# A change to a kernel

A Trainium2 kernel in raw Bass. Each change is traced through the code before it is run; then its result is given, and at the end why.

## The inputs

From the reference program:

~~~python
kernel_name = 'mk_xattn_ffn_d1_seqx_r4_38bf6c'
~~~

The reference program's inputs, by name, type and shape:

~~~text
x: float32 [4, 1024, 256]
ctx_1024: float32 [4, 154, 256]
L0_xattn_Wq: float32 [256, 256]
L0_xattn_Wk: float32 [256, 256]
L0_xattn_Wv: float32 [256, 256]
L0_xattn_Wp: float32 [256, 256]
L0_xattn_bp: float32 [256]
L0_xattn_ln_g: float32 [16]
L0_xattn_ln_b: float32 [16]
L0_ffn_W_gate_router: float32 [256, 8]
L0_ffn_expert_bias: float32 [8]
L0_ffn_Wg: float32 [8, 256, 192]
L0_ffn_Wu: float32 [8, 256, 192]
L0_ffn_Wd: float32 [8, 192, 256]
L0_ffn_Wg_s: float32 [256, 192]
L0_ffn_Wu_s: float32 [256, 192]
L0_ffn_Wd_s: float32 [192, 256]
~~~

## The kernel

This version passes the check below. Parts that the changes do not touch are left out, as marked.

~~~python
from contextlib import ExitStack
import concourse.bass as bass
from concourse import mybir
from concourse.bass import ds
import numpy as np
F32 = mybir.dt.float32
F16 = mybir.dt.float16
I32 = mybir.dt.int32
ALU = mybir.AluOpType
ACT = mybir.ActivationFunctionType
AX = mybir.AxisListType.X
P = 128
B, N, D = 4, 1024, 256
# ... lines 14 to 16 left out
G = H // GH
GW = GH * HD
KT = B + 1
R_ = M - P
CH = GH + 1
TT = 2
QH = 512
NB = B * N // QH
UNITS = NB * G
PIECES = B * N // (TT * P)
EARLY = 3
LATE = PIECES - 2
TILES = B * N // P
E, F = 8, 192
# ... lines 31 to 36 stand in the diff
GUARD = 64.0
NOWHERE = B * N
SPARE = (SLOTS - 2 * TILES) * P
QUADS = TILES // 4
PARTS = 4
PT = TILES // PARTS
PP = PIECES // PARTS
REGION = B * N + P
NOROW = E * REGION
ROWS = NOROW + SPARE
BIG = 1e30
BASE = 16
def quads(eng, tiles, body):
    body(0)
# ... lines 51 to 56 stand in the diff
          gate_c, x2_cols, sorted_rows, out):
    ctx = ExitStack()
    with ctx:
        def sb(name, shape, dt=F32):
            return ctx.enter_context(nc.sbuf_tensor(name, shape, dt))
        def ps(name, shape, dt=F32):
            return ctx.enter_context(nc.psum_tensor(name, shape, dt))
        def sem(name):
            return ctx.enter_context(nc.semaphore(name))
        def views(memory, *shapes):
            at, out_ = 0, []
            for shape in shapes:
                n_ = int(np.prod(shape))
                v_ = memory[:, at:at + n_]
                if len(shape) == 2:
                    v_ = v_.rearrange("p (a b) -> p a b", a=shape[0])
                if len(shape) == 3:
                    v_ = v_.rearrange("p (a b c) -> p a b c", a=shape[0], b=shape[1])
                out_.append(v_)
                at += n_
            return out_
# ... lines 78 to 88 left out
        X1 = sb("X1", [P, TILES, D])
        XR = sb("XR", [P, TILES, ROW])
        LGT = sb("LGT", [P, PP // 2, P])
        X2T = sb("X2T", [P, 2, TT * D])
        experts = sb("experts", [P, KC * E * 2 * F + FC * E * D])
        attn = sb("attn", [P, 2 * CH * QH + 3 * G * QH // 2])
        scores_in = sb("scores_in", [P, 2 * G * KT * P // 2 + 2 * B * G * P // 2])
        VS = sb("VS", [P, B, H, 2 * HD])
        VR = sb("VR", [P, B, G, GW])
        ON = sb("ON", [P, 2, 2 * HD])
        OR_ = sb("OR", [P, GH, HD])
        bias = sb("bias", [P, KT, H])
        biasR = sb("biasR", [P, B, G])
        guard = sb("guard", [P, 4])
        x_in = sb("x_in", [P, 2, KC, TT * P])
        OTT = sb("OTT", [P, 3, QH])
        rec = sb("rec", [P, 2, QH])
# ... lines 106 to 112 stand in the diff
        nq = sb("nq", [P, TT, G, GH, HD])
        qs = sb("qs", [P, TT, G, GH, 2, HD], F16)
        ostat = sb("ostat", [P, TT, 6])
        omv = sb("omv", [P, TT, 2])
        oln = sb("oln", [P, TT])
        orr = sb("orr", [P, TT])
        late_mv = sb("late_mv", [P, PIECES - LATE, TT, 2])
        late_r = sb("late_r", [P, PIECES - LATE, TT])
        pmem = attn[:, 0:2 * CH * QH]
        Pb = pmem.rearrange("p (a c n) -> p a c n", a=2, c=CH)
        qT = attn[:, 2 * CH * QH:].bitcast(F16).rearrange("p (a g n) -> p a g n", a=3, g=G)
        k_words = 2 * G * KT * P // 2
        KT_ = scores_in[:, 0:k_words].bitcast(F16).rearrange("p (l g n) -> p l g n", l=2, g=G)
        KR = scores_in[:, k_words:].bitcast(F16).rearrange("p (l g b n) -> p l g b n", l=2, g=G, b=B)
        scr = experts[:, :]
        khat_f, ktmp_f, kbias_f, khl_f, cen, wq_raw, wkv_sb, kss, kln, kr, gco = views(
            scr, (KT * D,), (KT * D,), (KT * D,), (2 * KT * D,), (KC, D), (KC, D), (KC, 2 * D), (KT * H,), (KT * H,), (KT * H,), (4, HD))
        khat, ktmp, kbias = (a.rearrange("p (r d) -> p r d", d=HD) for a in (khat_f, ktmp_f, kbias_f))
        khl = khl_f.bitcast(F16).rearrange("p (l t h a d) -> p l t h a d", l=2, t=KT, h=H, a=2)
# ... lines 132 to 142 stand in the diff
        gate = gate.bitcast(I32)
        spare_at = spare_at.bitcast(I32)
        xs_col, hs0, hs1, gs0, gs1 = views(scores_in[:, :], (2, 4, D), (2, 4, P), (2, 2, P), (4, P), (4, P))
        x_col, act_g, h_in, h_col = views(scores_in[:, :], (4, D), (4, F), (2, F), (4, D))
        x_row, y_out = views(VS[:, :, :, :].rearrange("p b h d -> p (b h d)"), (4, ROW), (4, D)) if False else (
            views(VS[:, :, :, :].rearrange("p b h d -> p (b h d)"), (4, ROW))[0], VR[:, :, :, :].rearrange("p b g d -> p (b g) d").rearrange(
                "p (k q) d -> p k (q d)", k=4))
        bankS = ps("bankS", [P, GH, 512])
        bankV = ps("bankV", [P, 512])
        bankD = ps("bankD", [P, 512])
        bankQ = ps("bankQ", [P, 512])
# ... lines 154 to 222 left out
        r_based = sem("r_based")
        spares = sem("spares")
        aside_n = {e_.engine: sem(f"aside{n_}") for n_, e_ in enumerate((nc.sync, nc.scalar, nc.vector, nc.gpsimd))}
# ... lines 226 to 244 left out
        f_ld = {k: [sem(f"{k}_ld{i}") for i in range(2)] for k in kinds_}
        f_xt, f_xc, f_gu, f_si, f_h, f_ht, f_hc, f_y, f_yd = (
            {k: sem(f"{k}_{n_}") for k in kinds_} for n_ in ("xt", "xc", "gu", "si", "h", "ht", "hc", "y", "yd"))
        e_dst = sem("e_dst")
        e_chain = sem("e_chain")
        y_st = [sem(f"y_st{i}") for i in range(4)]
# ... lines 251 to 256 left out
        def row_bank(h):
            return (bankV[:, :], bankD[:, :])[h]
# ... lines 259 to 273 left out
        def _(sp):
# ... lines 275 to 289 left out
            for b, (t0, t1) in enumerate(((EARLY * TT, 16), (16, TILES))):
                sp.dma_start(X1[:, t0:t1, :], x_t[:, t0:t1]).then_inc(x_rows[b + 1], 16)
            for dst, src in ((tri, tri_c[0]), (ones, tri_c[1]), (ebias, e_bias.partition_broadcast(P)), (rev, rev_c), (region, reg_c), (carry, reg_c),
                             (tokens, tok_c)):
# ... lines 294 to 322 left out
            def spare_rows(e):
                at = sp.value_load(spare_at[0:1, e:e + 1], min_val=0, max_val=NOROW - P)
                sp.dma_start(sorted_rows.rearrange("s p r -> (s p) r")[ds(at, P), :], fill_c[0]).then_inc(spare_in, 16)
# ... lines 326 to 333 left out
            for dst, src in ((tstart, tst_c), (gates_at, gate_c)):
# ... lines 335 to 346 left out
            for e in range(E):
                spare_rows(e)
            for a in range(QUADS - 3, QUADS):
                set_out(a)
            sp.wait_ge(spare_in, 16 * E)
            for i in range(4):
                sp.wait_ge(scat[i], 16 * (2 * TILES // 4))
            sp.wait_ge(routed, 1)
            sp.wait_ge(nowhere_set, 16)
            def load_rows(a):
                for h in range(2):
                    if not isinstance(a, int) or a >= 1:
# ... lines 359 to 370 stand in the diff
                pool.dma_start(early_x[n], xT.rearrange("(k p) t -> p k t", p=P)[:, :, 256 * n:256 * (n + 1)]).then_inc(x_early[n], 16)
            def load(n):
                pool.wait_ge(u_ready, 1 if n == EARLY + 1 else n - 1)
                pool.dma_start(x_in[:, n % 2, :, :], xT.rearrange("(k p) t -> p k t", p=P)[:, :, 256 * n:256 * (n + 1)]).then_inc(x_ld[n % 2], 16)
            for a_ in range(2):
                for c in range(2):
                    pool.memset(ON[:, a_, c * HD:(c + 1) * HD], float(a_ == c))
            pool.memset(KR[:, :, :, :, :], 0.0)
            pool.memset(VS[:, :, :, :], 0.0).then_inc(v_zero, 1)
            load(EARLY + 1)
            load(EARLY)
            pool.wait_ge(k_norm, 1)
            pool.wait_ge(k_co, 1)
            pool.tensor_tensor(kbias, khat, gco[:, 1, :].unsqueeze(1).to_broadcast([P, KT * H, HD]), ALU.mult).then_inc(k_bp, 1)
            pool.wait_ge(k_fin, 1)
            keys_h = ktmp.rearrange("p (t h) d -> p t h d", t=KT)
            for a_ in range(2):
                pool.wait_ge(k_hl, a_ + 1)
                last = pool.tensor_tensor(khl[:, 1, :, :, a_, :], keys_h, khl[:, 0, :, :, a_, :], ALU.subtract)
# ... lines 390 to 392 left out
            for j in range(GH):
                for b in range(B):
                    if j + b > 0:
                        pool.wait_ge(b_rem, B * j + b)
                    pool.tensor_copy(biasR[32 * j:32 * j + 32, b, :].unsqueeze(2),
# ... lines 398 to 410 left out
            def biased(m):
                pool.wait_ge(qv_ready, m + 1)
                pool.tensor_tensor(X1[:, TT * m:TT * m + TT], X1[:, TT * m:TT * m + TT],
                                   bp_sb[:, :].unsqueeze(1).to_broadcast([P, TT, D]), ALU.add).then_inc(bias_done, 1)
# ... lines 415 to 418 left out
            for i in range(4):
                at = SPARE // 4 * i
                pool.dma_start(out[B * N + at:B * N + at + SPARE // 4].rearrange("(a p) d -> a p d", p=P), fill_c[2 * i:2 * i + 2, :, 0:D]).then_inc(y_st[i], 16)
# ... lines 422 to 429 left out
            def scattered(c, j):
                t, k = PT * c + j // 2, j % 2
                scatter(XR[:, t, :], pos[:, k, t:t + 1])
# ... lines 433 to 445 left out
            for j in range(2 * PT):
# ... lines 447 to 450 left out
            for j in range(2 * PT):
                if j % 4 == 0:
                    landed()
                scattered(2, j)
            pool.wait_ge(placed, 4)
            pool.wait_ge(x2_ready, LATE)
            pool.wait_ge(l_x2, len(late))
            for j in range(2 * PT):
                if j % 4 == 0:
                    landed()
                scattered(3, j)
            pool.wait_ge(out_set, 16 * QUADS)
# ... lines 463 to 469 stand in the diff
                for k in range(min(i, 2)):
                    landed = pool.value_load(gate[0:1, k, i:i + 1], min_val=BASE, max_val=BASE + 4 * SLOTS)
                    pool.wait_ge(y_st[(i - 1 - k) % 4], landed)
                    aside(pool)
                pool.indirect_dma_start(out, bass.IndirectOffsetOnAxis(ap=dest[:, i:i + 1], axis=0), y_out[:, i % 4], None,
                                        bounds_check=B * N + SPARE - 1, oob_is_err=True, compute_op=ALU.add).then_inc(y_st[i % 4], 16)
        @block.scalar
        def _(act):
            act.preload_act_table_set("natural_log_exp_and_others")
            def square(n):
# ... lines 480 to 490 left out
            def high(n):
# ... lines 492 to 494 left out
                act.activation(qs[:, :, :, :, 0, :].rearrange("p t g j d -> p (t g j) d"),
                               nq[:, :, :, :, :].rearrange("p t g j d -> p (t g j) d"), ACT.Copy).then_inc(q_hi, 1)
            def columns_out(n):
                act.wait_ge(qt_ready, n + 1)
                act.activation(qT[:, (n // 2) % 3, :, 256 * (n % 2):256 * (n % 2) + 256],
                               q_bank(n).bitcast(F16).rearrange("p (g t) -> p g t", g=G), ACT.Copy).then_inc(q_done, 1)
            def turned(i):
                hl, g = halves[i]
                act.wait_ge(kt_rd, i + 1)
                act.activation(KT_[:, hl, g, :], turn_bank[i % 3].bitcast(F16)[:, 0:KT * P], ACT.Copy).then_inc(kt_act, 1)
            def value_rows(b2):
# ... lines 506 to 509 left out
                for a_ in range(2):
                    act.activation(dst[:, :, :, a_, a_ * HD:(a_ + 1) * HD], src[:, :, :, a_, :], ACT.Copy).then_inc(v_rows, 1)
# ... lines 512 to 525 left out
            for a_ in range(2):
                act.activation(khl[:, 0, :, :, a_, :], keys_h, ACT.Copy).then_inc(k_hl, 1)
# ... lines 528 to 568 left out
            def out_columns(m):
# ... lines 570 to 572 left out
                act.activation(X2T[:, m % 2, :], bankR[:, :], ACT.Copy).then_inc(x2t_sb, 1)
            def logit_exps(c):
# ... lines 575 to 577 left out
                rows = (bankR if c < PARTS - 1 else bankD)[:, 0:PT * 32].rearrange("p (t e) -> p t e", e=32)
                act.activation(ex, rows[:, :, 0:E], ACT.Exp, scale=-1.0).then_inc(r_exp, 1)
# ... lines 580 to 620 left out
                shared_first(a)
                shared_second(a)
            out_root(LATE - 1)
            denominators(UNITS - 2)
            shared_first(0)
            out_columns(LATE - 1)
            act.preload_act_table_set("natural_log_exp_and_others")
            for k, m in enumerate(late):
                act.wait_ge(l_ov, k + 1)
                act.activation(late_r[:, k], late_mv[:, k, :, 1], ACT.Ln).then_inc(l_ln, 1)
                act.wait_ge(l_ln, k + 1)
# ... lines 632 to 643 stand in the diff
                        act.activation(act_g[:, k], gate_bank(k)[:, 0:F], ACT.Silu).then_inc(f_si[kind], 1)
                    if more(a, tiles):
                        columns(a + 1)
                return gates
            for k, m in enumerate(late):
                act.wait_ge(l_xt, k + 1)
                act.wait_ge(x2t_st[k], 16 * (LATE // 2))
                act.activation(X2T[:, k, :], late_bank[k], ACT.Copy).then_inc(l_xs, 1)
            shared_second(0)
            shared(1)
            logit_exps(PARTS - 1)
            for a in range(2, QUADS):
                shared(a)
            columns(0)
            quads(act, SLOTS, ffn("e", SLOTS))
        @block.tensor
        def _(pe):
            def times_two(bank, width, columns, weights):
                for t in range(TT):
                    for k in range(KC):
                        last = pe.matmul(bank[:, t * width:(t + 1) * width], columns(t, k), weights[:, k, :], start=(k == 0), stop=(k == KC - 1))
# ... lines 665 to 670 left out
            def values(b2):
                if b2 >= 3:
                    pe.wait_ge(v_rows, 2)
                for b in range(2):
                    for k in range(KC):
                        at = (2 * b2 + b + (1 if b2 >= 2 else 0)) * P
                        last = pe.matmul(value_bank[b2 % 3][:, b * D:(b + 1) * D], c_x[:, k, at:at + P],
# ... lines 678 to 765 left out
            def weighted(u):
# ... lines 767 to 771 left out
                at = [(GW * (u % 2) + 32 * c, GW * (1 - u % 2) + 32 * c) for c in range(2)]
                ones_r = OR_[:, :, :].rearrange("p j d -> p (j d)")
                for a_ in range(2):
                    for c, (v_at, d_at) in enumerate(at):
                        pe.matmul(bankV[v_at:v_at + 32, :], VS[:, b, GH * g + 2 * c + a_, :], Pb[:, u % 2, 2 * c + a_, :], start=(a_ == 0), stop=False)
                    for c, (v_at, d_at) in enumerate(at):
                        pe.matmul(bankD[d_at:d_at + 32, :], ON[:, a_, :], Pb[:, u % 2, 2 * c + a_, :], start=(a_ == 0), stop=False)
                for c, (v_at, d_at) in enumerate(at):
                    pe.matmul(bankV[v_at:v_at + 32, :], VR[:, b, g, 32 * c:32 * c + 32], Pb[:, u % 2, GH, :], start=False, stop=True)
                for c, (v_at, d_at) in enumerate(at):
# ... lines 782 to 800 left out
            def counts(c, bank):
# ... lines 802 to 804 left out
                pe.matmul(bank[:, TT * E:TT * E + E], tri, total, start=True, stop=True)
                pe.matmul(bank[:, TT * E + E:TT * E + 2 * E], ones, total, start=True, stop=True).then_inc(r_sum, 1)
# ... lines 807 to 816 left out
            for n in range(NB):
                for g in range(G):
# ... lines 819 to 831 left out
                    else:
                        m = 2 * n - 2 + g // 2
                        if m >= 0:
# ... lines 835 to 837 left out
                            else:
# ... lines 839 to 841 left out
                                if c >= 1 and step == 2:
                                    pe.wait_ge(r_based, c)
# ... lines 844 to 858 left out
            def shared_down(a):
# ... lines 860 to 863 left out
                half = P // 2
                for t in range(2):
                    for r, bank in enumerate(banks):
                        pe.matmul(bank[:, t * D:(t + 1) * D], hs0[:, a % 2, 2 * r + t], wds_sb[:, 0, :], start=True, stop=False)
                    for r, bank in enumerate(banks):
                        rows = slice(half * r, half * r + half)
# ... lines 870 to 882 left out
                pe.wait_ge(l_x2, k + 1)
                turn_two(late_bank[k], XR[:, TT * m:TT * m + TT]).then_inc(l_xt, 1)
            shared_up(1, 1)
            pe.wait_ge(l_xs, 2)
            logits(late_bank[0]).then_inc(l_lg, 1)
            shared_down(0)
            shared_up(1, 2)
            pe.wait_ge(l_done, 1)
            logit_rows(late_bank[1])
            pe.wait_ge(o_done, LATE // 2)
            counts(2, bankR)
# ... lines 894 to 901 stand in the diff
            def ffn(kind, tiles):
                def four(a):
                    def up(k, e_):
                        if k % 2 == 0:
                            pe.wait_ge(f_xc["e"], 2 * a + (k // 2 + 1))
                        for c in range(KC):
                            rhs = wgu_sb[:, c, ds(e_, 1), :].rearrange("p o f -> p (o f)")
                            last = pe.matmul(gate_bank(k)[:, 0:2 * F], x_col[:, k, c * P:(c + 1) * P], rhs, start=(c == 0), stop=(c == KC - 1))
                        last.then_inc(f_gu[kind], 1)
                    def turn(k):
                        pe.wait_ge(f_h[kind], 4 * a + (k + 1))
                        for c in range(FC):
                            last = pe.transpose((bankQ, bankR)[k % 2][0:FP, c * P:(c + 1) * P], h_in[:, k % 2, c * FP:(c + 1) * FP], id32[:, :])
                        last.then_inc(f_ht[kind], 1)
                    def down(k, e_):
                        pe.wait_ge(f_hc[kind], 4 * a + (k + 1))
                        if k >= 2 or not isinstance(a, int) or a >= 1:
                            pe.wait_ge(f_yd[kind], 4 * a + (k - 1))
                        for c in range(FC):
                            rhs = wd_sb[0:FP, c, ds(e_, 1), :].rearrange("p o d -> p (o d)")
# ... lines 922 to 931 stand in the diff
                        if k >= 2:
# ... lines 933 to 943 stand in the diff
                shared_up(a, 1)
                if a == PARTS - 1:
                    counts(PARTS - 1, late_bank[0])
                shared_down(a - 1)
                shared_up(a, 2)
            for a in range(2, QUADS):
                shared(a)
            shared_down(QUADS - 1)
            pe.wait_ge(w_in, 16 * (KC + FC))
            pe.wait_ge(routed, 1)
            transposes(0, 0)
            transposes(0, 1)
            quads(pe, SLOTS, ffn("e", SLOTS))
        @block.vector
        def _(dve):
            link_n = [0]
            def link(ins):
                link_n[0] += 1
                ins.then_inc(pre, 1)
                dve.wait_ge(pre, link_n[0])
            each = lambda a, r: a.unsqueeze(1).to_broadcast([P, r, HD])
            dve.wait_ge(kv_in, 16 * 2)
            v = wkv_sb[:, :, 0:D].rearrange("p k (h d) -> p k h d", d=HD)
            link(dve.tensor_reduce(hmean[:, :, 0, :], v, AX, ALU.add))
            link(dve.tensor_scalar(hmean[:, :, 0, :], hmean[:, :, 0, :], 1.0 / HD, None, ALU.mult))
            for k in range(KC):
                last = dve.tensor_tensor(v[:, k], v[:, k], hmean[:, k, 0, :].unsqueeze(2).to_broadcast([P, H, HD]), ALU.subtract)
# ... lines 971 to 973 left out
            link(dve.tensor_reduce(hmean[:, :, 1, :], v, AX, ALU.add))
            link(dve.tensor_scalar(hmean[:, :, 1, :], hmean[:, :, 1, :], 1.0 / HD, None, ALU.mult))
            for k in range(KC):
                last = dve.tensor_tensor(wq_sb[:, k, :].rearrange("p (h d) -> p h d", d=HD), v[:, k],
                                         hmean[:, k, 1, :].unsqueeze(2).to_broadcast([P, H, HD]), ALU.subtract)
            last.then_inc(w_h, 1)
            dve.wait_ge(g_in, 16 * 4)
            link(dve.tensor_scalar(gco[:, 0:2, :], gb[:, :, :], SCALE, None, ALU.mult))
            link(dve.tensor_tensor(gco[:, 1, :], gco[:, 1, :], gb[:, 0, :], ALU.mult))
            dve.tensor_tensor(gco[:, 0, :], gco[:, 0, :], gb[:, 0, :], ALU.mult)
            link(dve.tensor_tensor(gco[:, 2, :], gb[:, 1, :], gb[:, 1, :], ALU.mult))
            link(dve.tensor_reduce(gco[:, 3, 0:1], gco[:, 2, :], AX, ALU.add))
            dve.tensor_scalar(gco[:, 3, 1:2], gco[:, 3, 0:1], SCALE, None, ALU.mult).then_inc(k_co, 1)
            dve.tensor_copy(OR_[:, :, :], own_sb[:, :].unsqueeze(2).to_broadcast([P, GH, HD]))
            def stats(t0, tiles):
                for t in range(tiles):
                    last = dve.bn_stats(xstat[:, t, :], X1[:, t0 + t, :])
                link(last)
                for t in range(tiles):
                    last = dve.bn_aggr(xmv[:, t, :], xstat[:, t, :])
                link(last)
                link(dve.tensor_scalar(qeps[:, 0:tiles], xmv[:, 0:tiles, 1], EPS, EPS, ALU.add, ALU.mult))
            def spreads(n, at):
# ... lines 997 to 999 left out
                link(dve.tensor_reduce(qss[:, n % 2], squares(n).rearrange("p (h d) -> p h d", d=HD), AX, ALU.add))
                for t in range(TT):
                    last = dve.tensor_scalar(qss[:, n % 2, t * H:(t + 1) * H], qss[:, n % 2, t * H:(t + 1) * H], 1.0 / HD,
                                             qeps[:, at + t:at + t + 1], ALU.mult, ALU.add)
                last.then_inc(qv_ready, 1)
            def queries(n):
# ... lines 1006 to 1009 left out
                dve.tensor_tensor(nq_h, q_bank(n).rearrange("p (h d) -> p h d", d=HD),
                                  qr[:, n % 2].unsqueeze(2).to_broadcast([P, TT * H, HD]), ALU.mult).then_inc(nq_ready, 1)
                hi, lo = (qs[:, :, :, :, l, :].rearrange("p t g j d -> p (t g j) d") for l in range(2))
                dve.wait_ge(q_hi, n + 1)
                dve.tensor_tensor(lo, nq_h, hi, ALU.subtract).then_inc(qs_ready, 1)
# ... lines 1015 to 1018 left out
            def value_rest(b2):
                dve.wait_ge(v_rd, b2 + 3)
                for b in range(2):
                    dve.tensor_tensor(VR[:, 2 * b2 + b].rearrange("p g (j d) -> p g j d", d=HD),
                                      value_bank[(b2 + 2) % 3][:, b * D:(b + 1) * D].rearrange("p (g j d) -> p g j d", g=G, d=HD),
                                      own_sb[:, :].unsqueeze(1).unsqueeze(3).to_broadcast([P, G, GH, HD]), ALU.mult).then_inc(v_rest, 1)
            dve.wait_ge(k_sq, 1)
            link(dve.tensor_reduce(kss, ktmp, AX, ALU.add))
            dve.tensor_scalar(kss, kss, 1.0 / HD, EPS, ALU.mult, ALU.add).then_inc(k_ss, 1)
# ... lines 1028 to 1030 left out
            dve.tensor_tensor(khat, key_bank.rearrange("p (r d) -> p r d", d=HD), kr.unsqueeze(2).to_broadcast([P, KT * H, HD]), ALU.mult) \
# ... lines 1032 to 1034 left out
            link(dve.tensor_tensor(ktmp, khat, each(gco[:, 0, :], KT * H), ALU.mult))
# ... lines 1036 to 1040 left out
            link(dve.tensor_reduce(bias_f, kbias, AX, ALU.add))
# ... lines 1042 to 1049 left out
            link(dve.tensor_reduce(kss, khat, AX, ALU.add))
            dve.tensor_scalar(kss, kss, float(HD), 1e-30, ALU.mult, ALU.add).then_inc(gu_in, 1)
# ... lines 1052 to 1057 left out
            dve.tensor_reduce(guard[:, 0:1], kr, AX, ALU.max).then_inc(k_u, 1)
            queries(2)
            dve.wait_ge(u_all, 1)
            link(dve.tensor_scalar(guard[:, 2:3], guard[:, 1:2], -1.0, GUARD, ALU.mult, ALU.add))
# ... lines 1062 to 1068 left out
            def norm(u):
# ... lines 1070 to 1074 left out
                link(dve.tensor_tensor(rec[:, 1], bankD[:, :], rec[:, 0], ALU.mult))
                link(dve.scalar_tensor_tensor(out=rec[:, 1], in0=rec[:, 1], scalar=-2.0, in1=rec[:, 0], op0=ALU.add, op1=ALU.mult))
                for at in (0, GW):
                    dve.scalar_tensor_tensor(out=OTT[at:at + GW, (u // 2) % 3, :], in0=bankV[at:at + GW, :], scalar=-1.0,
                                             in1=rec[GW - at:2 * GW - at, 1], op0=ALU.mult, op1=ALU.mult).then_inc(pv_norm, 1)
# ... lines 1080 to 1091 left out
            def out_rows(m):
# ... lines 1093 to 1095 left out
                for t in range(TT):
                    last = dve.tensor_scalar(XR[:, TT * m + t, 0:D], X1[:, TT * m + t], omv[:, t, 0:1], orr[:, t:t + 1], ALU.subtract, ALU.mult)
# ... lines 1098 to 1101 left out
            tile_of = lambda a: a.unsqueeze(2).to_broadcast([P, PT, E])
            of_e = lambda a: a.unsqueeze(1).to_broadcast([P, PT, E])
            def scored(c):
# ... lines 1105 to 1107 left out
                link(dve.tensor_scalar(ex, ex, 1.0, None, ALU.add))
                link(dve.reciprocal(sc, ex))
                link(dve.tensor_tensor(sbias, sc, of_e(ebias), ALU.add))
            def best(k):
                link(dve.tensor_reduce(small[:, 1], sbias, AX, ALU.max))
                link(dve.tensor_tensor(cand, sbias, tile_of(small[:, 1]), ALU.is_equal))
                link(dve.tensor_tensor(cand, cand, of_e(rev), ALU.mult))
                link(dve.tensor_reduce(small[:, 2 + k], cand, AX, ALU.max))
            def taken(k):
                oh = (oh1, oh2)[k]
                link(dve.tensor_tensor(oh, cand, tile_of(small[:, 2 + k]), ALU.is_equal))
                link(dve.tensor_tensor(cand, oh, sc, ALU.mult))
                link(dve.tensor_reduce(small[:, 4 + k], cand, AX, ALU.add))
                if k == 0:
                    link(dve.scalar_tensor_tensor(out=sbias, in0=oh, scalar=-BIG, in1=sbias, op0=ALU.mult, op1=ALU.add))
            def counted(c):
                link(dve.tensor_tensor(cum_a, oh1, oh2, ALU.add))
                a_, b_ = cum_a, cum_b
                for step_ in (1, 2, 4):
                    dve.tensor_copy(b_[:, 0:step_], a_[:, 0:step_])
                    link(dve.tensor_tensor(b_[:, step_:], a_[:, step_:], a_[:, 0:PT - step_], ALU.add))
                    a_, b_ = b_, a_
                if c >= 1:
                    dve.wait_ge(r_sum, c)
                dve.tensor_copy(total, a_[:, PT - 1, :]).then_inc(r_tot, 1)
            def weights():
                link(dve.tensor_tensor(slot, cum_b, oh1, ALU.subtract))
                link(dve.tensor_tensor(slot, slot, oh2, ALU.subtract))
                link(dve.tensor_tensor(small[:, 6], small[:, 4], small[:, 5], ALU.add))
                link(dve.tensor_scalar(small[:, 6], small[:, 6], 1e-20, None, ALU.add))
                link(dve.reciprocal(small[:, 7], small[:, 6]))
                link(dve.tensor_tensor(wts, small[:, 4:6], small[:, 7].unsqueeze(1).to_broadcast([P, 2, PT]), ALU.mult))
            def sums_of(c, bank):
# ... lines 1141 to 1146 stand in the diff
                for k, oh in enumerate((oh1, oh2)):
                    link(dve.tensor_tensor(cand, slot, oh, ALU.mult))
                    link(dve.tensor_reduce(pos_f[:, k], cand, AX, ALU.add))
                link(dve.tensor_copy(pos[:, :, PT * c:PT * c + PT], pos_f))
                link(dve.tensor_copy(XR[:, PT * c:PT * c + PT, D], tokens[:, PT * c:PT * c + PT]))
                link(dve.tensor_copy(XR[:, PT * c:PT * c + PT, D + 2:D + 4].rearrange("p t k -> p k t"), wts))
                dve.tensor_scalar(XR[:, PT * c:PT * c + PT, D + 1], small[:, 2], -1.0, float(E), ALU.mult, ALU.add).then_inc(placed, 1)
            for n in range(NB):
                for g in range(G):
                    u, pc = G * n + g, q_piece(n, g)
                    if g % 2 == 0:
# ... lines 1158 to 1202 left out
            def rows_of(k, m):
                dve.wait_ge(l_or, k + 1)
                for t in range(TT):
                    last = dve.tensor_scalar(XR[:, TT * m + t, 0:D], X1[:, TT * m + t], late_mv[:, k, t, 0:1], late_r[:, k, t:t + 1],
                                             ALU.subtract, ALU.mult)
                last.then_inc(l_x2, 1)
            def spare_rows():
                dve.wait_ge(t_in, 16 * 2)
                link(dve.tensor_tensor(count[:, 0], carry, region, ALU.subtract))
                n_i = count[:, 1].bitcast(I32)
                link(dve.tensor_scalar(n_i, count[:, 0], float(P - 1), None, ALU.add))
                link(dve.tensor_scalar(n_i, n_i, 7, 7, ALU.arith_shift_right, ALU.logical_shift_left))
                link(dve.tensor_copy(padded, n_i))
                dve.tensor_copy(spare_at, carry).then_inc(spares, 1)
            def tile_tables():
                a_, b_ = padded, sums[:, 0]
                for n_, step_ in enumerate((1, 2, 4)):
                    dve.tensor_copy(b_[:, 0:step_], a_[:, 0:step_])
                    link(dve.tensor_tensor(b_[:, step_:], a_[:, step_:], a_[:, 0:E - step_], ALU.add))
                    a_, b_ = b_, sums[:, 1 - n_ % 2]
# ... lines 1223 to 1234 stand in the diff
                link(dve.tensor_copy(rowt, behind))
                link(dve.tensor_scalar(etf, etf, float(E - 1), None, ALU.min))
# ... lines 1237 to 1253 stand in the diff
                        dve.wait_ge(f_si[kind], 4 * a + (k + 1))
                        if k >= 2 or not isinstance(a, int) or a >= 1:
                            dve.wait_ge(f_ht[kind], 4 * a + (k - 1))
                        dve.tensor_tensor(h_in[:, k % 2], act_g[:, k], gate_bank(k)[:, F:2 * F], ALU.mult).then_inc(f_h[kind], 1)
                    def columns(k):
                        dve.wait_ge(f_ht[kind], 4 * a + (k + 1))
                        aside(dve)
                        dve.tensor_copy(h_col[0:FP, k], (bankQ, bankR)[k % 2][0:FP, 0:D]).then_inc(f_hc[kind], 1)
                    def result(k):
                        dve.wait_ge(f_y[kind], 4 * a + (k + 1))
                        if not isinstance(a, int) or a >= 1:
                            dve.wait_ge(y_st[k], BASE + 16 * a)
                        dve.wait_ge(e_dst, 2 * a + (k // 2 + 1))
                        aside(dve)
                        w_k = w_slot[:, ds(4 * a + k, 1)]
                        dve.tensor_tensor(y_out[:, k], down_bank(k), w_k.to_broadcast([P, D]), ALU.mult).then_inc(f_yd[kind], 1)
                    inner(0)
                    inner(1)
                    columns(0)
# ... lines 1273 to 1286 stand in the diff
                for r, bank in enumerate((bankS[:, 3, :], bankQ[:, :])):
                    xt = X1[:, 4 * a + 2 * r:4 * a + 2 * r + 2]
                    dve.tensor_tensor(xt, xt, bank.rearrange("p (t d) -> p t d", t=2), ALU.add).then_inc(s_yd, 1)
            def shared_first(a):
                dve.wait_ge(s_gu, 3 * a + 2)
                dve.wait_ge(s_si, 2 * a + 1)
                if a >= 2:
                    dve.wait_ge(s_y, a - 1)
                dve.tensor_tensor(hs0[:, a % 2], gs0, bankS[:, 1, :].rearrange("p (t c) -> p t c", t=4), ALU.mult).then_inc(s_h, 1)
            def shared_second(a):
                half = P // 2
                dve.wait_ge(s_gu, 3 * a + 3)
                dve.wait_ge(s_si, 2 * a + 2)
                for r in range(2):
                    last = dve.tensor_tensor(hs1[half * r:half * r + half, a % 2], gs1[0:half, 2 * r:2 * r + 2],
                                             bankS[half:P, 2, 2 * P * r:2 * P * r + 2 * P].rearrange("p (t c) -> p t c", t=2), ALU.mult)
# ... lines 1303 to 1324 left out
            scored(PARTS - 1)
# ... lines 1326 to 1332 left out
            counted(PARTS - 1)
            weights()
            shared_first(3)
            sums_of(PARTS - 1, late_bank[0])
            places_of(PARTS - 1)
# ... lines 1338 to 1347 left out
            quads(dve, SLOTS, ffn("e", SLOTS))
_OUT = (B, N, D)
def kernel(**inputs):
# ... lines 1351 to 1364 left out
    a["wr"] = np.concatenate([g["L0_ffn_W_gate_router"], np.zeros((D, 32 - E), np.float32)], axis=1)
# ... lines 1366 to 1375 left out
    gate, up, down = g["L0_ffn_Wg_s"], g["L0_ffn_Wu_s"], g["L0_ffn_Wd_s"]
    a["wgu_s"] = np.ascontiguousarray(np.concatenate([gate[:, :P], up[:, :P], gate[:, P:], up[:, P:]], axis=1))
    a["wd_s"] = np.ascontiguousarray(np.stack([down[:P], np.concatenate([down[P:], down[P:]])], axis=1))
    a["e_bias"] = g["L0_ffn_expert_bias"]
    row = np.arange(P)
    a["tri_c"] = np.stack([row[:, None] < row[None, :], np.ones((P, P), bool)]).astype(np.float32)
    a["rev_c"] = np.tile(np.arange(E, 0, -1, dtype=np.float32), (P, 1))
    a["reg_c"] = np.tile(np.arange(E, dtype=np.float32) * REGION, (P, 1))
    a["tok_c"] = (np.arange(TILES)[None, :] * P + row[:, None]).astype(np.float32)
    a["tst_c"] = np.tile(np.arange(SLOTS, dtype=np.float32) * P, (P, 1))
    a["fill_c"] = np.zeros((SPARE // P, P, ROW), np.float32)
    a["fill_c"][:, :, D] = NOWHERE + np.arange(SPARE).reshape(-1, P)
    i = np.arange(SLOTS)
    a["gate_c"] = np.tile(np.stack([BASE + 16 * ((i - 1) // 4), BASE + 16 * ((i - 2) // 4)]).astype(np.float32), (P, 1, 1))
# ... lines 1390 to 1397 left out
~~~

## The check

Each version is built for the chip and then run in the instruction-level simulator with its race detector on. The run must end, and the outputs must be finite and agree with the reference within bounds. A version can fail by a data race, a semaphore race, a deadlock, NaN or inf, wrong values, a read of memory that it has not written, or a refusal by the build. The simulator fills memory that was never written with NaN and refuses most reads of bytes that still belong to an earlier tile. The race detector takes semaphore waits and drains, with what follows from them, as order. Queue order serves between TensorE's matmuls and transposes, except in the row-tile case below; on another engine it does not order a compute instruction's write after an earlier compute instruction's read, whatever the distance. It also counts as data races, when nothing orders them, two engines on one PSUM bank and 32-partition quadrant, reads included; two matmuls from different row tiles of one tiling mode into one bank and quadrant; and two Pool instructions in which different Q7 cores both read or both write the same 16 partitions, the cores being counted from each operand's start partition. A wait on an engine's compute instruction covers its earlier compute instructions. Most reads of SBUF or PSUM bytes last written under another tensor's name are refused, padding included.

## Change 1, to the kernel above

~~~diff
--- before.py
+++ after.py
@@ -31,6 +31,7 @@
 FC = 2
 FP = F // FC
 SLOTS = 2 * TILES + E
+USED = SLOTS - 1
 ROW = D + 4
 SCALE = 8.0 / HD
 EPS = 1e-5
@@ -51,6 +52,8 @@
     with eng.Fori(1, tiles // 4 - 1) as a:
         body(a)
     body(tiles // 4 - 1)
+def of_four(a, tiles):
+    return min(4, USED - 4 * a) if isinstance(a, int) else 4
 def more(a, tiles):
     return not (isinstance(a, int) and a == tiles // 4 - 1)
 def build(nc, x, xT, ctxT, wq, wkv, wp, bp, ln_g, ln_b, centre, ident, ident16, own, wr, wgu, wd, wgu_s, wd_s, e_bias, tri_c, rev_c, reg_c, tok_c, tst_c, fill_c,
@@ -106,7 +109,7 @@
         xstat = sb("xstat", [P, EARLY * TT, 6])
         xmv = sb("xmv", [P, EARLY * TT, 2])
         qeps = sb("qeps", [P, EARLY * TT])
-        route = sb("route", [P, 2 * P + 3 * E + TILES + 9 * PT * E + 8 * PT + 3 * E + 4 * PT + 2 * TILES])
+        route = sb("route", [P, 2 * P + 3 * E + TILES + 9 * PT * E + 8 * PT + 4 * E + 4 * PT + 2 * TILES])
         qss = sb("qss", [P, 2, TT * H])
         qln = sb("qln", [P, 2, TT * H])
         qr = sb("qr", [P, 2, TT * H])
@@ -132,11 +135,11 @@
         c_x, = views(XR[:, :, :].rearrange("p t r -> p (t r)"), (KC, (KT + B) * P))
         early_x = [x_in[:, 0], x_in[:, 1], OTT[:, 0, 0:KC * TT * P].rearrange("p (k t) -> p k t", k=KC)]
         wgu_sb, wd_sb = views(experts[:, :], (KC, E, 2 * F), (FC, E, D))
-        (tri, ones, ebias, rev, region, tokens, ex, sc, sbias, cand, oh1, oh2, cum_a, cum_b, slot, small, carry, total, base, pos_f, pos, wts) = views(
-            route[:, :], (P,), (P,), (E,), (E,), (E,), (TILES,), *[(PT, E)] * 9, (8, PT), (E,), (E,), (E,), (2, PT), (2, TILES), (2, PT))
+        (tri, ones, ebias, rev, region, tokens, ex, sc, sbias, cand, oh1, oh2, cum_a, cum_b, slot, small, carry, total, base, half, pos_f, pos, wts) = views(
+            route[:, :], (P,), (P,), (E,), (E,), (E,), (TILES,), *[(PT, E)] * 9, (8, PT), (E,), (E,), (E,), (E,), (2, PT), (2, TILES), (2, PT))
         pos = pos.bitcast(I32)
-        (tstart, gates_at, wide, etf, etile, behind, rowt, sel, w_slot, dest, gate, flags, count, padded, sums, spare_at) = views(
-            attn[:, :], (SLOTS,), (2, SLOTS), (SLOTS, E), (SLOTS,), (SLOTS,), (SLOTS,), (SLOTS,), (3, 2), (SLOTS,), (SLOTS,), (2, SLOTS), (2, SLOTS), (2, E), (E,), (2, E), (E,))
+        (tstart, gates_at, wide, etf, etile, behind, rowt, sel, w_slot, dest, gate, flags, count, padded, sums, spare_at, wide_h, of_half, step_h, early) = views(
+            attn[:, :], (SLOTS,), (2, SLOTS), (SLOTS, E), (SLOTS,), (SLOTS,), (SLOTS,), (SLOTS,), (3, 2), (SLOTS,), (SLOTS,), (2, SLOTS), (2, SLOTS), (2, E), (E,), (2, E), (E,), (SLOTS, E), (SLOTS,), (E,), (SLOTS,))
         etile = etile.bitcast(I32)
         rowt = rowt.bitcast(I32)
         dest = dest.bitcast(I32)
@@ -359,12 +362,12 @@
                         sp.wait_ge(f_xt["e"], 2 * a + (h - 1))
                         sp.wait_ge(e_dst, 2 * a + (h - 1))
                     aside(sp)
-                    for k in (2 * h, 2 * h + 1):
+                    for k in range(2 * h, min(2 * h + 2, of_four(a, SLOTS))):
                         at = sp.value_load(rowt[0:1, ds(4 * a + k, 1)], min_val=0, max_val=ROWS // P - 1)
                         sp.dma_start(x_row[:, k], sorted_rows[ds(at, 1), :, :].rearrange("o p r -> p (o r)")).then_inc(f_ld["e"][h], 16)
             quads(sp, SLOTS, load_rows)
             for i in range(4):
-                sp.wait_ge(y_st[i], BASE + 4 * SLOTS)
+                sp.wait_ge(y_st[i], BASE + 16 * len(range(i, USED, 4)))
         @block.gpsimd
         def _(pool):
             for n in range(EARLY):
@@ -463,7 +466,7 @@
             for k in range(4):
                 pool.wait_ge(y_st[k], BASE)
             pool.wait_ge(routed, 1)
-            for i in range(SLOTS):
+            for i in range(USED):
                 pool.wait_ge(f_yd["e"], i + 1)
                 if i >= 3:
                     pool.wait_ge(y_st[(i - 3) % 4], BASE + 16 * ((i - 3) // 4 + 1))
@@ -632,12 +635,13 @@
                 act.activation(late_r[:, k], late_r[:, k], ACT.Exp, scale=-0.5).then_inc(l_or, 1)
             def columns(a):
                 for h in range(2):
+                    two = min(2, of_four(a, SLOTS) - 2 * h)
                     act.wait_ge(f_xt["e"], 2 * a + (h + 1))
-                    act.activation(x_col[:, 2 * h:2 * h + 2], row_bank(h).rearrange("p (t c) -> p t c", t=2), ACT.Copy) \
+                    act.activation(x_col[:, 2 * h:2 * h + two], row_bank(h).rearrange("p (t c) -> p t c", t=2)[:, 0:two], ACT.Copy) \
                         .then_inc(f_xc["e"], 1)
             def ffn(kind, tiles):
                 def gates(a):
-                    for k in range(4):
+                    for k in range(of_four(a, tiles)):
                         act.wait_ge(f_gu[kind], 4 * a + (k + 1))
                         if not isinstance(a, int) or a >= 1:
                             act.wait_ge(f_h[kind], 4 * a + (k - 3))
@@ -894,8 +898,9 @@
             def expert(tile):
                 return pe.value_load(etile[0:1, ds(tile, 1)], min_val=0, max_val=E - 1)
             def transposes(a, h):
-                pe.wait_ge(f_ld["e"][h], 32 * a + 32)
-                for t in range(2):
+                two = min(2, of_four(a, SLOTS) - 2 * h)
+                pe.wait_ge(f_ld["e"][h], 32 * a + 16 * two)
+                for t in range(two):
                     for k in range(KC):
                         last = pe.transpose(row_bank(h)[:, (t * KC + k) * P:(t * KC + k + 1) * P], x_row[:, 2 * h + t, k * P:(k + 1) * P], id32[:, :])
                 last.then_inc(f_xt["e"], 1)
@@ -922,10 +927,11 @@
                             last = pe.matmul(down_bank(k), h_col[0:FP, k, c * P:(c + 1) * P], rhs,
                                              start=(c == 0), stop=(c == FC - 1))
                         last.then_inc(f_y[kind], 1)
+                    tiles_ = of_four(a, tiles)
                     e_ = [expert(4 * a)] + [None] * 3
-                    for k in range(4):
+                    for k in range(tiles_):
                         up(k, e_[k])
-                        if k < 3:
+                        if k < tiles_ - 1:
                             e_[k + 1] = expert(4 * a + (k + 1))
                         if k >= 1:
                             turn(k - 1)
@@ -933,11 +939,11 @@
                             down(k - 2, e_[k - 2])
                     if more(a, tiles):
                         transposes(a + 1, 0)
-                    turn(3)
-                    down(2, e_[2])
+                    turn(tiles_ - 1)
+                    down(tiles_ - 2, e_[tiles_ - 2])
                     if more(a, tiles):
                         transposes(a + 1, 1)
-                    down(3, e_[3])
+                    down(tiles_ - 1, e_[tiles_ - 1])
                 return four
             def shared(a):
                 shared_up(a, 0)
@@ -1141,6 +1147,9 @@
                 dve.wait_ge(r_sum, c + 1)
                 link(dve.tensor_tensor(base, carry, bank[:, TT * E:TT * E + E], ALU.add))
                 dve.tensor_tensor(carry, carry, bank[:, TT * E + E:TT * E + 2 * E], ALU.add).then_inc(r_based, 1)
+                if c == PARTS // 2 - 1:
+                    dve.wait_ge(r_based, c + 1)
+                    link(dve.tensor_tensor(half, carry, region, ALU.subtract))
             def places_of(c):
                 dve.wait_ge(r_based, c + 1)
                 link(dve.tensor_tensor(slot, slot, of_e(base), ALU.add))
@@ -1223,12 +1232,24 @@
                 ends = a_
                 link(dve.tensor_tensor(wide, tstart.unsqueeze(2).to_broadcast([P, SLOTS, E]), ends.unsqueeze(1).to_broadcast([P, SLOTS, E]), ALU.is_ge))
                 link(dve.tensor_reduce(etf, wide, AX, ALU.add))
+                dve.tensor_tensor(step_h[:, 0:E - 1], half[:, 1:E], half[:, 0:E - 1], ALU.subtract)
+                link(dve.tensor_scalar(step_h[:, E - 1:E], half[:, E - 1:E], -1.0, None, ALU.mult))
+                link(dve.tensor_tensor(wide_h, wide, step_h.unsqueeze(1).to_broadcast([P, SLOTS, E]), ALU.mult))
+                link(dve.tensor_reduce(of_half, wide_h, AX, ALU.add))
+                link(dve.tensor_scalar(of_half, of_half, half[:, 0:1], None, ALU.add))
                 link(dve.tensor_tensor(wide, wide, padded.unsqueeze(1).to_broadcast([P, SLOTS, E]), ALU.mult))
                 link(dve.tensor_reduce(behind, wide, AX, ALU.add))
                 link(dve.tensor_tensor(behind, tstart, behind, ALU.subtract))
                 for k in range(2):
                     last = dve.tensor_scalar(flags[:, k], behind, float(P * (k + 1)), 16.0, ALU.is_lt, ALU.mult)
                 link(last)
+                link(dve.tensor_tensor(of_half, behind, of_half, ALU.subtract))
+                dve.tensor_scalar(early, of_half, float(-P), None, ALU.is_le)
+                link(dve.tensor_scalar(of_half, of_half, 0.0, None, ALU.is_ge))
+                for k in range(2):
+                    both, at = wide_h[:, k + 1:, k], flags[:, k, k + 1:]
+                    link(dve.tensor_tensor(both, early[:, k + 1:], of_half[:, 0:SLOTS - 1 - k], ALU.mult))
+                    link(dve.scalar_tensor_tensor(out=at, in0=both, scalar=0.5, in1=at, op0=ALU.is_lt, op1=ALU.mult))
                 link(dve.tensor_tensor(gate, flags, gates_at, ALU.add))
                 link(dve.scalar_tensor_tensor(out=behind, in0=etf, scalar=float(REGION), in1=behind, op0=ALU.mult, op1=ALU.add))
                 link(dve.tensor_scalar(behind, behind, 1.0 / P, None, ALU.mult))
@@ -1237,17 +1258,19 @@
                 dve.tensor_copy(etile, etf).then_inc(routed, 1)
             def places(a):
                 for h in range(2):
-                    dve.wait_ge(f_ld["e"][h], 32 * a + 32)
+                    two = min(2, of_four(a, SLOTS) - 2 * h)
+                    dve.wait_ge(f_ld["e"][h], 32 * a + 16 * two)
                     aside(dve)
-                    of_row = lambda c: x_row[:, 2 * h:2 * h + 2, D + c]
-                    dve.tensor_copy(dest[:, ds(4 * a + 2 * h, 2)], of_row(0))
-                    dve.tensor_tensor(sel[:, 0], of_row(1), etf[:, ds(4 * a + 2 * h, 2)], ALU.is_equal).then_inc(e_chain, 1)
+                    of_row = lambda c: x_row[:, 2 * h:2 * h + two, D + c]
+                    dve.tensor_copy(dest[:, ds(4 * a + 2 * h, two)], of_row(0))
+                    dve.tensor_tensor(sel[:, 0, 0:two], of_row(1), etf[:, ds(4 * a + 2 * h, two)], ALU.is_equal).then_inc(e_chain, 1)
                     dve.wait_ge(e_chain, 4 * a + (2 * h + 1))
-                    dve.tensor_tensor(sel[:, 1], sel[:, 0], of_row(2), ALU.mult)
-                    dve.scalar_tensor_tensor(out=sel[:, 2], in0=sel[:, 0], scalar=-1.0, in1=of_row(3), op0=ALU.add, op1=ALU.mult).then_inc(e_chain, 1)
+                    dve.tensor_tensor(sel[:, 1, 0:two], sel[:, 0, 0:two], of_row(2), ALU.mult)
+                    dve.scalar_tensor_tensor(out=sel[:, 2, 0:two], in0=sel[:, 0, 0:two], scalar=-1.0, in1=of_row(3), op0=ALU.add, op1=ALU.mult) \
+                        .then_inc(e_chain, 1)
                     dve.wait_ge(e_chain, 4 * a + (2 * h + 2))
                     aside(dve)
-                    dve.tensor_tensor(w_slot[:, ds(4 * a + 2 * h, 2)], sel[:, 1], sel[:, 2], ALU.subtract).then_inc(e_dst, 1)
+                    dve.tensor_tensor(w_slot[:, ds(4 * a + 2 * h, two)], sel[:, 1, 0:two], sel[:, 2, 0:two], ALU.subtract).then_inc(e_dst, 1)
             def ffn(kind, tiles):
                 def four(a):
                     def inner(k):
@@ -1273,14 +1296,18 @@
                     inner(2)
                     columns(1)
                     result(0)
-                    inner(3)
+                    four_ = of_four(a, tiles) == 4
+                    if four_:
+                        inner(3)
                     columns(2)
                     result(1)
-                    columns(3)
+                    if four_:
+                        columns(3)
                     result(2)
                     if more(a, tiles):
                         places(a + 1)
-                    result(3)
+                    if four_:
+                        result(3)
                 return four
             def shared_result(a):
                 dve.wait_ge(s_y, a + 1)
~~~

### Trace

1. The diff in order.
   - `USED = SLOTS - 1` and `of_four(a, tiles)`: loop bounds.
   - `route`: grows by E words for a new view `half`.
   - `attn` views: new `wide_h`, `of_half`, `step_h`, `early`.
   - SP `load_rows`: row loads per quad, `f_ld`; the final `y_st` waits.
   - Pool: scatter loop over `USED`.
   - ACT: `columns` and `gates` trips.
   - PE: `transposes` wait and trips, then the up/turn/down trips.
   - DVE `sums_of`: writes `half` at c = 1.
   - DVE `tile_tables`: clears some `flags`.
   - DVE `places`: width `two`, `f_ld` wait.
   - DVE `four`: skips k = 3 in the last quad.

2. Counts. B*N = 4096, so TILES = 32, SLOTS = 72, E = 8, USED = 71. There are 8192 assignments, exactly 64 tiles of 128. Each expert's rounding up adds less than one tile, and the total number of missing rows is a multiple of 128 below 8*128, so at most 7 tiles are added. 71 slots always hold every assignment. Slot 71 was always filler, so dropping it loses nothing.

3. `of_four`. `quads` calls `body(0)`, a Fori body with a from 1 to 16, and `body(17)`. For a = 0 the result is min(4, 71) = 4; for the loop register it is 4; for a = 17 it is min(4, 71-68) = 3. Only the last quad shortens.

4. Last quad loads. h = 0 loads k = 68 and 69; h = 1 has range(2, min(4, 3)), one load. `f_ld[0]` reaches 32*18 = 576 and its waiters ask 32*17+32 = 576. `f_ld[1]` reaches 544+16 = 560 and `transposes` and `places` ask 32*17 + 16*1 = 560. The counts agree, so no hang comes from here.

5. Last quad on PE. With `tiles_` = 3 the loop gives up(0), up(1), turn(0), up(2), turn(1), down(0). After it come turn(2), down(1), down(2). Each k runs once. `e_` is filled for 1 and 2 by `if k < tiles_ - 1`. DVE runs inner 0 to 2, columns 0 to 2, result 0 to 2. `f_gu`, `f_si`, `f_h`, `f_ht`, `f_hc`, `f_y` and `f_yd` each reach 4*17+3 = 71, and the largest waits are 4*17+3. Is there a cycle? turn(2) needs inner(2), issued before columns(1); result(1) needs down(1), which needs columns(1). No cycle is visible.

6. ACT `columns` for a = 17, h = 1 takes `two` = 1 and reads the first 256 columns of `row_bank(1)`, which are the columns that the single transposed tile wrote. Unwritten or stale columns are not read.

7. Pool and the tail. Slots 0 to 70 scatter. `y_st[0]`, `[1]` and `[2]` get 18 each, BASE+288; `y_st[3]` gets 17, BASE+272. The SP waits use `len(range(i, USED, 4))`, giving 18, 18, 18, 17. They meet.

8. Space. `route` grows by 32 bytes per partition, matching the extra (E,) view. In `attn` the old views take 72+144+576+5*72+6+2*72+2*144+16+8+16+8 = 1638 words; the new ones add 576+72+8+72 = 728. With GH = 4 and G = 4 the tensor has 2*5*512 + 3072 = 8192 words. It fits. All four new views are written by DVE before DVE reads them.

9. `half`. After c = 1 `carry` holds region + rows from the first two parts. The added lines wait `r_based` >= 2, raised by the `carry` update itself, then link the subtraction. `carry` is next changed after that link. The name `half` in `shared_second` and `shared_down` is local there, so the view is not shadowed in `sums_of`.

10. Meaning of the new flags. `wide` marks ends at or before the slot's start, so the sum of `step_h` over it plus `half[0]` is half[etf]; for etf = 8 it telescopes to 0. `behind - half <= -128` means that all 128 rows are of the first two parts; `>= 0` means none is. Such tiles share no token, and the early one is full, so it holds no filler destination. Clearing the gate for that pair is arithmetically sound. Shapes for k = 0: `wide_h[:, 1:, 0]`, `early[:, 1:]` and `of_half[:, 0:71]` are 71 long; for k = 1 all are 70. The values come out right if the instructions are ordered.

11. Ordering in `tile_tables`. `step_h` halves: the first write is unlinked, the second linked, and the wait covers both. `wide_h` reads `wide` and is linked before `wide` is overwritten. `link(dve.tensor_tensor(of_half, behind, of_half, ALU.subtract))` is linked. Then:
   `dve.tensor_scalar(early, of_half, float(-P), None, ALU.is_le)`
   `link(dve.tensor_scalar(of_half, of_half, 0.0, None, ALU.is_ge))`
   Does anything stand between the read of `of_half` in the first and the write of all 72 words of `of_half` in the second? `link` attaches its increment to the second instruction and waits after it. The first has no increment, and no wait or drain comes between.

12. Is queue order enough? The check says that on an engine other than TensorE queue order does not order a write after an earlier read, whatever the distance. The Trainium skill's VectorE page describes the automatic pipeline DRAIN as a start-to-start gap and not a visibility fence; it is no explicit drain instruction here. The two accesses cover the same bytes of `attn` on all 128 partitions. The wait after the second instruction covers `early` only for what follows it, too late for this pair. Elsewhere this function keeps such pairs apart: in `sums_of`, `base` reads `carry` under a link before `carry` is rewritten.

13. Remaining places. `both` of k = 0 lies in column 0 of `wide_h`, of k = 1 in column 1, each linked. `places` keeps its `e_chain` waits, so `sel` and `w_slot` are ordered; the width-1 forms are legal SBUF slices.

14. Weighing. The shortened last quad, counts, space and gate arithmetic close. The write to `of_half` after an unordered read of it remains, in straight-line code that is met on every run before any expert tile is processed. The forecast is a data race reported there.

Verdict before the run: it fails with a data race (chance of passing: 6 in 100).

### Result

The version deadlocked.

~~~text
DeadlockException: Deadlock detected!
simulate(): machine quiescent with 14 timeline(s) still parked — deadlock:
  The program has branches, so an instruction said to be still to come may never run.
  Core 0: PE is stuck at I-5738 (Matmult, kernel.py:905): e_ld1 (Sem210) is 560 and must be >= 576. Everything found on this core that adds to it has run; SP I-504 (DMACopy, kernel.py:367) is the last in program order.
  Core 0: DVE is stuck at I-7341 (EventSemaphore, just before kernel.py:1265): e_ld1 (Sem210) is 560 and must be >= 576. Everything found on this core that adds to it has run; SP I-504 (DMACopy, kernel.py:367) is the last in program order.
  Core 0: SP is stuck at I-507 (EventSemaphore, just after kernel.py:367): y_st0 (Sem222) is 288 and must be >= 304. PL I-2744 (DMACopy, kernel.py:477) would add 16, but comes 21 instructions after I-2692, where PL is stuck.
  Core 0: ACT is stuck at I-3694 (Activation, kernel.py:640): e_xt (Sem211) is 35 and must be >= 36. PE I-5713 (Matmult, kernel.py:905) adds 
~~~

## Trying a fix

PE in `transposes` and DVE in `places` wait for e_ld1 >= 576, but it stops at 560. SP runs `load_rows(17)` with an integer and loads one tile for h = 1: 544 + 16. Quad 17's transposes, columns and places are instead issued by the preceding body, as `a + 1`. That body is the Fori body at 16, so `of_four` sees a register expression and returns 4, giving 32*17 + 32. ACT's e_xt wait for 36 (35 reached) and SP's y_st0 wait for 304 (288 reached) follow; the ACT line is cut. The change's `isinstance` test in `of_four` set this off. The consumers need integer 17, so quad 16 must stand outside the loop. Doing this in `quads` mends all three and keeps slot 71 unloaded. Step 11's unordered pair on `of_half` is real by the check's rule and gets a link too.

~~~diff
--- before.py
+++ after.py
@@ -50,6 +50,7 @@
 def quads(eng, tiles, body):
     body(0)
-    with eng.Fori(1, tiles // 4 - 1) as a:
+    with eng.Fori(1, tiles // 4 - 2) as a:
         body(a)
+    body(tiles // 4 - 2)
     body(tiles // 4 - 1)
 def of_four(a, tiles):
@@ -1245,5 +1246,5 @@
                 link(last)
                 link(dve.tensor_tensor(of_half, behind, of_half, ALU.subtract))
-                dve.tensor_scalar(early, of_half, float(-P), None, ALU.is_le)
+                link(dve.tensor_scalar(early, of_half, float(-P), None, ALU.is_le))
                 link(dve.tensor_scalar(of_half, of_half, 0.0, None, ALU.is_ge))
                 for k in range(2):
~~~

The loop covers 1 to 15, then 16 and 17 run as integers. Calls with 16 + 1 get `two` = 1 for h = 1, and PE and DVE ask 560, the count SP supplies; ACT reads only the written half. The added link orders the read of `of_half` before its rewrite. No space is added. The risks are the first execution of the three-tile tail and the left-out `aside` and bank waits, which likely treat an integer quad as they already do for 17. Chance of passing: 85 in 100.

The patched version passed the check.

The run confirms that all bodies now agree on the last quad, though the patched version was not run on a chip. The `quads` hunk cures the fault; nothing of the change is given up, and one more copy of the body is emitted. The link on `early` is not proven: "is real by the check's rule" is an argument and not a reported race. The printed rule does not let queue order serve for this pair, and the link supplies the missing order.

## Why change 1 failed

The deciding rule is the code's own: `isinstance(a, int)` is evaluated while the program is built, so a call emitted from the dynamic body has the general width on every trip, the last one included. Before the change all quads had four tiles, so it did not matter which body emitted a quad's code.

No further increment exists, so a chip would wait too; the Trainium skill's page on debugging hangs names unsatisfiable semaphore waits as a cause. The chip case is not run.

The trace in hindsight. Step 4 is the wrong one: "`f_ld[1]` reaches 544+16 = 560 and `transposes` and `places` ask 32*17 + 16*1 = 560." It assumed that the consumers meet quad 17 with an int. Step 3 tested `of_four` only on the bodies' own `a`. The printed `if more(a, tiles): transposes(a + 1, 0)` shows that `body(17)` makes no such call. Step 6's `two` = 1 and step 13's "width-1 forms" were not built in the failing version for the same reason; the patched version builds them. Step 14's claim that the shortened last quad and the counts close rests on step 4 and falls with it.

Steps 11 and 12 forecast a race on `of_half`. The failing run executed that pair without the link and reported a deadlock and no race, and the patched version links it. The Trainium skill's VectorE page measures stale same-engine reads after writes, which is a different case from this write after a read.

Step 8's 1638 counts one SLOTS view too many; the old views take 1566 words, which still fits.

To carry over. When a Python-time test on the loop index shortens the last trip of a kernel with peeled ends, list for each engine which call emits that trip's code: one that works a trip ahead reaches it from the dynamic loop, where the index is not an int, and its waits must match what the other engine's peeled trip increments.
